# A change to a kernel

A Trainium2 kernel in raw Bass. Each change is traced through the code before it is run; then its result is given, and at the end why.

## The inputs

From the reference program:

~~~python
kernel_name = 'mk_adaln_ffn_d2_seqx_r8_6aba30'
~~~

The reference program's inputs, by name, type and shape:

~~~text
x: float32 [32, 32, 512]
itok_B_8_3872: int32 [32]
itok_Bx16_0_63: int32 [32, 16]
itok_B_207_1644: int32 [32]
L0_cond_log_dt: float32 [32]
L0_cond_C: float32 [32, 64, 2]
L0_cond_log_A_real: float32 [32, 64]
L0_cond_A_imag: float32 [32, 64]
L0_cond_D: float32 [32]
L0_ffn_base_w: float32 [512, 512]
L0_ffn_base_b: float32 [512]
L0_ffn_A: float32 [64, 512]
L0_ffn_B: float32 [16, 512, 64]
L0_ffn_router_w: float32 [16, 512]
L1_cond_Wq: float32 [4096, 512]
L1_cond_Wk: float32 [1024, 512]
L1_cond_Wv: float32 [1024, 512]
L1_cond_Wo: float32 [512, 4096]
L1_cond_q_norm_w: float32 [128]
L1_cond_k_norm_w: float32 [128]
L1_cond_k_cache: float32 [64, 32, 8, 128]
L1_cond_v_cache: float32 [64, 32, 8, 128]
L1_ffn_gate_w: float32 [8, 512]
L1_ffn_lora_A: float32 [8, 64, 512]
L1_ffn_lora_B: float32 [8, 512, 64]
~~~

## The kernel

This version passes the check below. Parts that the changes do not touch are left out, as marked.

~~~python
from contextlib import ExitStack
import numpy as np
import concourse.bass as bass
from concourse import mybir
ALU = mybir.AluOpType
ACT = mybir.ActivationFunctionType
AX_X = mybir.AxisListType.X
F32 = mybir.dt.float32
F32R = mybir.dt.float32r
I32 = mybir.dt.int32
U32 = mybir.dt.uint32
P = 128
B, S, HID = 32, 32, 512
TOK = B * S
NT = TOK // P
NJ = HID // P
# ... lines 17 to 20 left out
D, HQ, HK = 128, 32, 8
REP = HQ // HK
# ... lines 23 to 39 left out
C_FR = C_F + NJ
C_M = C_FR + NJ
# ... lines 42 to 47 left out
def constants():
# ... lines 49 to 51 left out
    for j in range(NJ):
# ... lines 53 to 58 left out
    half = np.arange(0, D, 2, dtype=np.float32) / np.float32(D)
# ... lines 60 to 65 left out
KB = 256
SLOT = 16 // 2 * KB
M_U, M_Y, M_BW, M_BT = 48 * KB, 64 * KB, 80 * KB, 88 * KB
# ... lines 69 to 71 left out
NCH = (HQ + 2 * HK) * D // 512
NROT = (HQ + HK) * D // 512 * NT
NST = NCH * NT
M_END = 114 * KB
def adaln_program(nc, x, len0, table, seqlens, log_dt, Cc, log_A, A_im, Dskip, base_w, base_b, ffnA, ffnB,
                  router_w, Wq, Wk, Wv, Wo, qnw, knw, k_cache, v_cache, gate_w, lora_A, lora_B, const, out, scratch):
    def dap(t, offset, dims):
        return bass.AP(t.tensor, offset, dims)
    kpad, kT, qT, knT, vn, woT, oT, x1d = (scratch(n, s) for n, s in (
        ("kpad", [S, KPAD]),
        ("kT", [PAGES * P, HK * PSIZE]),
        ("qT", [B, P, HQ * S]),
        ("knT", [B, P, HK * S]),
        ("vn", [B, S, HK * D]),
        ("woT", [HQ * D, HID]),
        ("oT", [B, P, HQ * S]),
        ("x1d", [TOK, HID]),
    ))
    with ExitStack() as ctx:
# ... lines 91 to 95 left out
        A_ = sb("A_", 64 * KB)
# ... lines 97 to 99 left out
        M_ = sb("M_", M_END)
        x1T = sb("x1T", NJ * TOK)
        small = sb("small", NJ * 152)
        leni = sb("leni", B, I32)
        lenf = sb("lenf", B)
        biasc = sb("biasc", NJ)
# ... lines 106 to 108 left out
        maskf = tabi[:, 0:NJ * B].bitcast(F32)
        maskr = tabi[:, NJ * B:2 * NJ * B].bitcast(F32)
# ... lines 111 to 114 left out
        PS = ctx.enter_context(nc.psum_tensor("PS", [P, 8 * 512], F32))
        def v(t, offset, *dims, p0=0, rows=P, dt=None):
            pitch = t[:, :].ap[0][0]
            return bass.AP(t, p0 * pitch + offset, [[pitch, rows], *[list(d) for d in dims]])
        def bank(k, cols=512, off=0, rows=P):
            return PS[0:rows, k * 512 + off:k * 512 + off + cols]
# ... lines 121 to 125 left out
        tp_act, tp_dve = sem("tp_act"), sem("tp_dve")
# ... lines 127 to 140 left out
        lx_ok, le_ok = sem("lx_ok"), sem("le_ok")
        rh_done, rh_cp, bc_done, z_ok = sem("rh_done"), sem("rh_cp"), sem("bc_done"), sem("z_ok")
# ... lines 143 to 156 left out
        wo_out, ot_out = sem("wo_out"), [sem("ot_out0"), sem("ot_out1")]
        hg_in = [sem("hg_in0"), sem("hg_in1")]
        hh_ok, hl_ok, hd_done = sem("hh_ok"), sem("hl_ok"), sem("hd_done")
        pt_done, pt_cp, o_done, o_cp = (sem(n) for n in ("pt_done", "pt_cp", "o_done", "o_cp"))
        at_cp = sem("at_cp")
        ha_done, ha_cp, ob_done, ob_cp, out_done = (sem(n) for n in ("ha_done", "ha_cp", "ob_done", "ob_cp", "out_done"))
        def raw(par, k, j, rows=P, t=None):
            return v(M_ if t is None else t, par * SLOT + k * 512 + j * P, [1, P], rows=rows)
        def slot_all(par, t=None):
# ... lines 166 to 177 left out
        def rows_of(w, first):
            return dap(w, first * 512, [[512, P], [P * 512, 4], [1, 512]])
        def dst_small(j):
            return small[:, j * 152:(j + 1) * 152]
        def wide(t, offset):
            return v(t, offset, [1, 512])
# ... lines 184 to 189 left out
        A_Z1, A_CT, A_RH, A_SM = 0, 40 * KB, 44 * KB, 48 * KB
# ... lines 191 to 196 left out
        M_OT, M_QT, M_QS = 56 * KB, 104 * KB, 33 * KB
        M_KS, RING = 16 * KB, 4
        A_OG, A_WG, M_HD, M_LA, M_LB = 0, 32 * KB, 16 * KB, 40 * KB, 48 * KB
# ... lines 200 to 202 left out
        def _(sp):
            sp.dma_start(v(A_, 0, [P, 2], [1, P], rows=16), dap(Cc, 0, [[P, 16], [16 * P, 2], [1, P]])).then_inc(par_in, 16)
            sp.dma_start(v(A_, 256, [NSTATE, 2], [1, NSTATE], rows=16), dap(log_A, 0, [[NSTATE, 16], [16 * NSTATE, 2], [1, NSTATE]])).then_inc(par_in, 16)
            sp.dma_start(v(A_, 384, [NSTATE, 2], [1, NSTATE], rows=16), dap(A_im, 0, [[NSTATE, 16], [16 * NSTATE, 2], [1, NSTATE]])).then_inc(par_in, 16)
            with nc.allow_non_contiguous_dma(reason="32 numbers"):
                sp.dma_start(v(A_, 512, [1, 2], rows=16), dap(log_dt, 0, [[1, 16], [16, 2]])).then_inc(par_in, 16)
            sp.dma_start(leni[:, :], dap(len0, 0, [[0, P], [1, B]])).then_inc(len_in, 16)
            sp.dma_start(v(stat, 0, [1, S], rows=1), dap(Dskip, 0, [[S, 1], [1, S]])).then_inc(d_in, 16)
# ... lines 211 to 214 left out
            def slot_experts(par, n, w, first, t=None):
                sp.wait_ge(tp_done, n * 4 - 4)
                for e in range(8):
                    sp.dma_start(v(M_ if t is None else t, par * SLOT + e * R0, [512, 4], [1, R0]),
                                 dap(w, (first + e) * HID * R0, [[R0, P], [P * R0, 4], [1, R0]])).then_inc(slot_in[par], 16)
# ... lines 220 to 224 left out
            sp.dma_start(v(A_, A_X, [HID, NT], [1, HID]), dap(x, 0, [[HID, P], [P * HID, NT], [1, HID]])).then_inc(x_in, 16)
            for i in range(2):
                slot_experts(i, 2 + i, ffnB, 8 * i)
            def key_load(i, half):
                slot(half, i * 2 + 4 + half,
                     dap(k_cache, i * (512 * HK * D) + half * 512, [[HK * D, P], [P * HK * D, 4], [1, 512]]))
            def key_store(i, half):
                sp.wait_ge(tp_act, i * 4 + (10 + 2 * half))
                sp.wait_ge(tp_dve, i * 4 + (10 + 2 * half))
                sp.dma_start(dap(kT, i * (16 * P * 256) + half * 128, [[256, P], [P * 256, 16], [1, 128]]),
# ... lines 235 to 241 left out
            def queries(b, par, first=False):
                if not first:
                    sp.wait_ge(kl_ok, b * HK - HK)
                sp.dma_start(v(M_, M_QT + par * HQ * S, [1, HQ * S]), dap(qT, b * (P * HQ * S), [[HQ * S, P], [1, HQ * S]])).then_inc(q_in[par], 16)
                sp.dma_start(v(A_, A_KT + par * KTB + L * HK, [1, HK * S]), dap(knT, b * (P * HK * S), [[HK * S, P], [1, HK * S]])).then_inc(q_in[par], 16)
                for s in range(NPP if first else KG, NPP):
                    page = sp.value_load(v(A_, A_TR + s + b * NPP, [1, 1], rows=1).bitcast(I32), min_val=0, max_val=PAGES - 1)
                    sp.dma_start(v(A_, A_KT + par * KTB + s * 256, [1, 256]),
                                 dap(kT, page * (P * 256), [[256, P], [1, 256]])).then_inc(q_in[par], 16)
            def chunk_load(par, n, c):
                w, first = (Wq, c) if not isinstance(c, int) or c < 8 else (Wk, c - 8) if c < 10 else (Wv, c - 10)
                slot(par, n, dap(w, first * (512 * 512), [[512, P], [P * 512, 4], [1, 512]]))
            def wo_load(n, c):
                slot(0, n, dap(Wo, c * 512, [[HQ * D, P], [P * HQ * D, 4], [1, 512]]))
# ... lines 256 to 259 left out
            sp.dma_start(dap(x1d, 0, [[HID, P], [P * HID, NT], [1, HID]]), v(A_, A_XT, [HID, NT], [1, HID])).then_inc(x1_out, 16)
            def pair_store(c, q):
# ... lines 262 to 266 left out
                if late:
                    dst = dap(vn, q * (2 * P * HK * D) + (c - 10) * 512, [[HK * D, P], [P * HK * D, 2], [1, 512]])
                elif isinstance(c, int) and c >= 8:
                    dst = dap(knT, q * (8 * P * HK * S) + (c - 8) * 128, [[HK * S, P], [P * HK * S, 8], [1, 128]])
                else:
                    dst = dap(qT, c * 128 + q * (8 * P * HQ * S), [[HQ * S, P], [P * HQ * S, 8], [1, 128]])
                src = v(M_, M_ST + (q % 2) * 1024, *(([512, 2], [1, 512]) if late else ([128, 8], [1, 128])))
                sp.dma_start(dst, src).then_inc(st_out[q % 2], 16)
            def chunk_moves(c, last, load, load_wo=None):
                if last is not None:
                    pair_store(last, 2)
                    pair_store(last, 3)
                    if not isinstance(last, int) or last < 8:
                        sp.wait_ge(wj_act, last * 6 + 10)
                        sp.wait_ge(wj_dve, last * 6 + 10)
                        sp.dma_start(dap(woT, last * (4 * D * HID), [[HID, P], [P * HID, 4], [1, HID]]),
# ... lines 283 to 301 left out
            slot(0, 32, rows_of(lora_A, 0), x1T)
            slot_experts(1, 33, lora_B, 0, x1T)
# ... lines 304 to 313 left out
            def new_values(b, par):
                t, o = VAL[par]
                sp.dma_start(v(t, o + 4096, [1, HK * D], rows=S), dap(vn, b * (S * HK * D), [[HK * D, S], [1, HK * D]])).then_inc(vn_in[par], 16)
            def outputs(b, par):
                sp.wait_ge(o_cp, b * HK + HK)
                sp.dma_start(dap(oT, b * (P * HQ * S), [[HQ * S, P], [1, HQ * S]]), v(M_, M_OT + par * HQ * S, [1, HQ * S])).then_inc(ot_out[par], 16)
# ... lines 320 to 327 left out
            with sp.Fori(1, B // 2) as i:
                for par in range(2):
                    b = i * 2 + par
                    queries(b, par)
                    sp.wait_ge(o_done, b * HK - HK)
                    outputs(i * 2 + (par - 2), par)
                    new_values(b, par)
            def heads(g, par):
                sp.dma_start(v(A_, A_WG + par * 2048, [HID, 4], [1, HID]),
                             dap(woT, g * (4 * D * HID), [[HID, P], [P * HID, 4], [1, HID]])).then_inc(hg_in[par], 16)
                sp.dma_start(v(A_, A_OG + par * 4096, [128, B - 2], [1, 128]),
# ... lines 339 to 355 stand in the diff
            sp.dma_start(v(M_, M_XB, [HID, NT], [1, HID]), dap(x1d, 0, [[HID, P], [P * HID, NT], [1, HID]])).then_inc(x1_back, 16)
            with sp.Fori(1, HQ // 8) as i:
                for par in range(2):
                    sp.wait_ge(hl_ok, i * 8 + (4 * par - 4))
                    heads(i * 2 + par, par)
                    heads_end(i * 2 + par, par)
            for t in range(NT):
                sp.wait_ge(ob_cp, t + 1)
                sp.dma_start(dap(out, t * P * HID, [[HID, P], [1, HID]]), v(M_, M_XB + t * HID, [1, HID])).then_inc(out_done, 16)
            sp.wait_ge(out_done, 16 * NT)
        @block.gpsimd
        def _(pool):
            pool.dma_start(cst[:, :], const).then_inc(cst_in, 16)
            with nc.allow_non_contiguous_dma(reason="a column of 512 numbers"):
                pool.dma_start(biasc[:, :], dap(base_b, 0, [[1, P], [P, NJ]])).then_inc(cst_in, 16)
            pool.dma_start(seqi[:, :], dap(seqlens, 0, [[0, P], [1, B]])).then_inc(seq_in, 16)
            pool.wait_ge(x_in, 16)
            for t in range(NT):
                nc.gpsimd.tensor_copy(v(M_, M_Y + t * HID, [P, NJ], [1, P]),
                                      v(A_, A_X + t * HID + P - 1, [P, NJ], [-1, P])).then_inc(xrev_ok, 1)
# ... lines 376 to 378 left out
            pool.dma_start(dap(kpad, 0, [[KPAD, S], [1, P - 1]]), zeros).then_inc(pad_out, 16)
            pool.wait_ge(taps_sb, 1)
            pool.dma_start(dap(kpad, P - 1, [[KR, KQ], [KPAD, S], [1, KR]]), v(A_, A_KQ, [KR, S], [1, KR], rows=KQ)).then_inc(taps_out, 16)
            pool.wait_ge(taps_out, 16)
            pool.wait_ge(pad_out, 16)
            for g in range(4):
                if g == 2:
                    pool.wait_ge(xt_done, NT)
                pool.dma_start(v(A_, g * 8 * 512, [512, 8], [1, 512]),
                               dap(kpad, g * 8 * KPAD, [[1, P], [KPAD, 8], [1, 512]])).then_inc(hank_in[g], 16)
            pool.wait_ge(conv_done, 8)
            pool.wait_ge(conv_cp, 8)
            pool.dma_start(tabi[:, :], dap(table, 0, [[0, P], [1, B * NPP]])).then_inc(tab_in, 16)
            pool.dma_start(v(A_, A_RP + 5 * 512, [1, D]), dap(qnw, 0, [[0, P], [1, D]])).then_inc(nw_in, 16)
            pool.dma_start(v(A_, A_RP + 5 * 512 + D, [1, D]), dap(knw, 0, [[0, P], [1, D]])).then_inc(nw_in, 16)
            with pool.Fori(0, NROT // 2) as i:
                for g in range(2):
                    pool.wait_ge(ab_ok, i * 2 + (g + 1))
                    nc.gpsimd.tensor_tensor(wide(x1T, X_RA + g * 512), wide(x1T, X_RA + g * 512),
                                            wide(x1T, X_RB + g * 512), ALU.add).then_inc(rot_ok, 1)
            pool.wait_ge(wo_out, 128)
            pool.dma_start(v(A_, A_TR, [1, B * NPP], rows=1).bitcast(I32), dap(table, 0, [[B * NPP, 1], [1, B * NPP]])).then_inc(tr_in, 16)
# ... lines 401 to 404 left out
            def gather_keys(b, par, first=False):
                if not first:
                    pool.wait_ge(kl_ok, b * HK - HK)
# ... lines 408 to 412 left out
                nc.gpsimd.tensor_tensor(stat[:, 61:62], cst[:, 0:1], cst[:, 0:1], ALU.add)
# ... lines 414 to 417 left out
            def gather_values(b, par, first=False):
                if not first:
                    pool.wait_ge(o_done, b * HK - HK)
                    nc.gpsimd.tensor_tensor(stat[:, 62:63], cst[:, 0:1], cst[:, 0:1], ALU.add)
# ... lines 422 to 439 left out
        def _(pe):
            def tp(o, i, rows=P):
                return nc.tensor.transpose(o, i, cst[0:rows, C_ID:C_ID + rows])
            def mm(o, l, r, start, stop):
                return nc.tensor.matmul(o, l, r, start=start, stop=stop)
            def slot_jobs(par, n, landed, small_slot=False, before=None, t=None):
                before = n if before is None else before
                pe.wait_ge(slot_in[par], landed)
                for j in range(4):
                    if before:
                        pe.wait_ge((tp_act, tp_dve)[j % 2], before * 2 - 1 + j // 2)
                    for k in range(2 if small_slot else 4):
                        rows = E0 + E1 if small_slot and k else P
                        last = tp(bank(j, rows, k * P), raw(par, k, j, rows, t), rows)
                    last.then_inc(tp_done, 1)
# ... lines 455 to 462 left out
            slot_jobs(0, 0, 64, small_slot=True)
            pe.wait_ge(taps_in, 1)
            for g in range(2):
                for hh in range(16):
                    o = bank(5 + g, KR, hh * KR, rows=KQ)
                    for c in range(2):
                        last = mm(o, v(A_, A_SR + c * 256 + hh * KQ, [1, KQ], p0=64 * g, rows=64),
                                  v(A_, A_EM + c * 768 + hh * NX, [1, KR], p0=64 * g, rows=64), c == 0, c == 1)
            last.then_inc(taps_ps, 1)
            slot_jobs(1, 1, 16)
            pe.wait_ge(tp_act, 4)
            pe.wait_ge(tp_dve, 4)
            pe.wait_ge(x_in, 16)
            for t in range(NT):
# ... lines 477 to 479 left out
                for j in range(NJ):
# ... lines 481 to 485 left out
                for j in range(NJ):
                    last = tp(bank(2 + q, P, j * P), v(M_, M_Y + t * HID + j * P, [1, P]))
# ... lines 488 to 490 left out
            for n, landed in ((2, 192), (3, 144)):
                slot_jobs(n % 2, n, landed)
            for h in range(S):
# ... lines 494 to 501 left out
                for d in range(NJ):
                    last = mm(bank(4 + g % 4, (NJ - d) * B, q * P + d * B),
                              v(A_, h * 512 + d * P, [1, P]),
                              v(M_, M_U + h * B, [TOK, NJ - d], [1, B]), d == 0, d == NJ - 1)
# ... lines 506 to 508 left out
            for t in range(NT):
                for j in range(NJ):
                    last = mm(bank(4, E0, t * E0), v(M_, M_Y + j * TOK + t * P, [1, P]),
                              v(small, j * 152 + P, [1, E0]), j == 0, j == NJ - 1)
            last.then_inc(lg_done, 1)
            for half in range(2):
                for j in range(NJ):
                    last = mm(bank(5 + half), v(small, j * 152, [1, P]),
                              v(M_, M_Y + j * TOK + half * 512, [1, 512]), j == 0, j == NJ - 1)
                last.then_inc(rh_done, 1)
            def weights_to_experts(n, e):
                pe.wait_ge(cw_ok, n + 1)
                for t in range(NT):
                    last = tp(bank(2 + t // 4, P, (t % 4) * P, rows=e), v(A_, A_SM + 14 * P + t * e, [1, e]))
# ... lines 523 to 528 stand in the diff
                for a in range(E0 // 2):
                    n = half * 8 + a
                    if n >= 2:
                        pe.wait_ge(z_ok, n - 1)
                    mm(bank(2 + n % 2), v(cst, C_S0 + a * P, [1, P], rows=E0),
                       v(A_, A_CT + half * 512, [1, 512], rows=E0), True, True).then_inc(bc_done, 1)
            for half in range(2):
                pe.wait_ge(z_ok, half * 8 + 8)
                for j in range(NJ):
                    n = half * 4 + j
                    if n == 0:
                        pe.wait_ge(rh_cp, 2)
# ... lines 541 to 548 stand in the diff
                    last.then_inc(y_done, 1)
                    if n == 0:
                        pe.wait_ge(z_ok, 16)
                    slot_jobs(n % 2, 4 + n, (208 if n % 2 == 0 else 152) + 8 * n)
            def weight_job(par, j, landed, act=None, dve=None):
                if j == 0:
                    pe.wait_ge(slot_in[par], landed)
                if act is not None:
                    pe.wait_ge(wj_act, act)
                    pe.wait_ge(wj_dve, dve)
                for k in range(4):
# ... lines 560 to 564 left out
            for t in range(NT):
                if t >= 2:
                    pe.wait_ge(r_cp, t - 1)
                for j in range(NJ):
                    last = tp(bank(6 + t % 2, P, j * P), v(x1T, j * TOK + t * P, [1, P]))
                last.then_inc(r_done, 1)
            pe.wait_ge(r_cp, NT)
            pe.wait_ge(tp_act, 24)
            pe.wait_ge(tp_dve, 24)
            pe.wait_ge(xl_ok, 1)
            def turn(s, g, first):
# ... lines 576 to 578 left out
                for a in range(4):
                    last = tp(bank(6 + g, P, a * P), v(x1T, X_RA + g * 512 + a * P, [1, P]))
                last.then_inc(rt_done, 1)
            def project_chunk(c, par):
                known = isinstance(c, int)
                base = blocks_before(c)
                for t in range(NT):
# ... lines 586 to 594 left out
                    for j in range(NJ):
                        xh, xl = (rounded(a + j * TOK + t * P, P) for a in (M_XH, M_XL))
                        wh, wl = (rounded(M_W[par] + a + j * 512) for a in (0, 8 * KB))
                        mm(bank(t % 4), xh, wh, j == 0, False)
                        mm(bank(t % 4), xh, wl, False, False)
                        last = mm(bank(t % 4), xl, wh, False, j == NJ - 1)
# ... lines 601 to 604 left out
                        b = base + max(0, t - 1)
                        weight_job(next_slot(c)[1], t, next_slot(c)[2], b, b)
                    if t >= 4 and (not known or c < 8):
                        b = (3, 4, 5, 5)[t - 4]
                        weight_job(0, t - 4, c * 16 + 288, base + b, base + (4 if t == 6 else b))
            project_chunk(0, 0)
            project_chunk(1, 1)
            with pe.Fori(1, 4) as i:
                project_chunk(i * 2, 0)
                project_chunk(i * 2 + 1, 1)
            for c in range(8, NCH):
# ... lines 616 to 625 stand in the diff
                n = i * 16 + u
                pe.wait_ge(kl_ok, n + 1)
                if not isinstance(n, int) or n >= 2:
                    pe.wait_ge(sm_ok, n - 1)
                qh, ql = (rounded(M_QS + (u % RING) * 2 * P + a, P) for a in (0, P))
                for o, first, cols in ((bank(2 * (u % 2), 9 * S, 512 - 9 * S), 0, 9 * S), (bank(2 * (u % 2) + 1, 8 * S), 9 * S, 8 * S)):
                    kh, kl = (rounded(M_KS + (u % RING) * 2 * KEYS + a + first, cols) for a in (0, KEYS))
                    mm(o, qh, kh, True, False)
                    mm(o, qh, kl, False, False)
                    last = mm(o, ql, kh, False, True)
                last.then_inc(s_done, 1)
# ... lines 637 to 644 left out
            def values(i, u):
                n = i * 16 + u
                par, h = (u // HK) % 2, u % HK
# ... lines 648 to 651 left out
                if not isinstance(n, int) or n >= 2:
                    pe.wait_ge(o_cp, n - 1)
                t, o = VAL[par]
                for c in range(5):
                    last = mm(bank(6 + u % 2, P), v(t, o + c * 1024 + h * D, [1, D]),
                              v(M_, M_P + (u % 2) * 640 + c * P, [1, P]), c == 0, c == 4)
                last.then_inc(o_done, 1)
            def two_batches(i):
                for u in range(16):
                    n = i * 16 + u
                    if not isinstance(n, int) or n + 2 < B * HK:
                        scores(i, u + 2)
                    turn(i, u)
                    if u >= 1:
                        values(i, u - 1)
                    elif not isinstance(i, int) or i >= 1:
                        values(i - 1, 15)
            scores(0, 0)
            scores(0, 1)
            two_batches(0)
            with pe.Fori(1, B // 2 - 1) as i:
# ... lines 673 to 679 stand in the diff
                for j in range(NJ):
                    for half in range(2):
                        o = bank(j * 2 + half)
                        mm(o, rounded(wh + j * P, P), rounded(oh + half * 512), start, False)
                        mm(o, rounded(wl + j * P, P), rounded(oh + half * 512), False, False)
                        last = mm(o, rounded(wh + j * P, P), rounded(ol + half * 512), False, stop)
                last.then_inc(hd_done, 1)
            project_head(0, 0, True, False)
            project_head(1, 1, False, False)
            with pe.Fori(1, HQ // 2 - 1) as i:
                for r in range(2):
                    project_head(i * 2 + r, r, False, False)
            project_head(HQ - 2, 0, False, False)
            project_head(HQ - 1, 1, False, True)
            pe.wait_ge(at_cp, 8)
            for t in range(NT):
                for j in range(NJ):
# ... lines 697 to 702 stand in the diff
                for a in range(E1 // 2):
# ... lines 704 to 713 stand in the diff
                half = t // 4
                pe.wait_ge(z_ok, 16 + half * 4 + 4)
                if t >= 2:
                    pe.wait_ge(ob_cp, t - 1)
                for a in range(E1 // 2):
                    last = mm(bank(6 + t % 2), v(A_, half * 2048 + a * 512 + (t % 4) * P, [1, P]),
                              v(M_, M_LB + a * 512, [1, 512]), a == 0, a == E1 // 2 - 1)
                last.then_inc(ob_done, 1)
        @block.scalar
        def _(act):
            def copy(o, i):
                return nc.scalar.activation(o, i, ACT.Copy)
            def even_jobs(n, dst):
                for j in (0, 2):
                    act.wait_ge(tp_done, n * 4 + j + 1)
                    copy(*dst(j)).then_inc(tp_act, 1)
            act.wait_ge(exp_arg, 1)
            nc.scalar.activation(v(A_, A_BIG + 4 * 768, [1, 768]), v(A_, A_BIG + 4 * 768, [1, 768]), ACT.Exp).then_inc(exp_ok, 1)
            act.wait_ge(sin_arg, 1)
            nc.scalar.activation(v(A_, A_BIG + 768, [1, 768]), v(A_, A_BIG + 3 * 768, [1, 768]), ACT.Sin).then_inc(sin_ok, 1)
            nc.scalar.activation(v(A_, A_BIG + 2 * 768, [1, 768]), v(A_, A_BIG + 3 * 768, [1, 768]), ACT.Sin, scale=0.5).then_inc(sin_ok, 1)
            even_jobs(0, lambda j: (dst_small(j), bank(j, 152)))
            act.wait_ge(taps_ps, 1)
            copy(v(A_, A_KQ, [1, S * KR], rows=KQ), v(PS, 5 * 512, [1, S * KR], rows=KQ)).then_inc(taps_cp, 1)
            even_jobs(1, lambda j: (wide(M_, M_BW + j * 512), bank(j)))
            for t in range(NT):
                act.wait_ge(xf_done, t + 1)
                copy(v(x1T, t * P, [TOK, NJ], [1, P]), v(PS, (t % 2) * 512, [P, NJ], [1, P])).then_inc(xf_cp, 1)
            for i in range(2):
                even_jobs(2 + i, lambda j: (wide(M_, M_BT + (4 * i + j) * 512), bank(j)))
            def stage_keys(m):
# ... lines 745 to 747 left out
                even_jobs(4 + m, lambda j: (v(A_, A_KS[half] + j * S, [128, 16], [1, S]), v(PS, j * 512, [S, 16], [1, S])))
            def exp_logits(n, e):
                act.wait_ge(lx_ok, n + 1)
                nc.scalar.activation(v(A_, A_SM + P, [1, NT * e]), v(A_, A_SM, [1, NT * e]), ACT.Exp).then_inc(le_ok, 1)
            for half in range(2):
                act.wait_ge(rh_done, half + 1)
                copy(wide(A_, A_RH + half * 512), bank(5 + half)).then_inc(rh_cp, 1)
            exp_logits(0, E0)
            act.wait_ge(rope_arg, 1)
            nc.scalar.activation(wide(A_, A_RP + 1024), wide(A_, A_RP), ACT.Sin).then_inc(rope_sin, 1)
            nc.scalar.activation(wide(A_, A_RP + 1536), wide(A_, A_RP), ACT.Sin, scale=0.5).then_inc(rope_sin, 1)
            for n in range(8):
                act.wait_ge(x1_ok, n + 1)
                o = (n % 4) * TOK + (n // 4) * 512
                copy(rounded(M_XH + o), wide(x1T, o)).then_inc(xh_ok, 1)
                stage_keys(n)
            def chunk_job(n, par, j):
                act.wait_ge(tp_done, n * 4 + (j + 1))
                copy(rounded(M_W[par] + j * 512), bank(4 + j % 2)).then_inc(wj_act, 1)
            for j in range(4):
                chunk_job(12, 0, j)
            for t in range(NT):
                act.wait_ge(r_done, t + 1)
                copy(wide(A_, A_XT + t * HID), bank(6 + t % 2)).then_inc(r_cp, 1)
            def project_chunk(c, par):
                known = isinstance(c, int)
                def normalise(s, g, b, early):
# ... lines 775 to 777 left out
                    for a in range(4):
                        last = nc.scalar.activation(v(x1T, X_XN + g * 512 + a * P, [1, P]), bank(b, P, a * P), ACT.Copy,
# ... lines 780 to 784 left out
                def turned(s, cc, t):
                    act.wait_ge(rt_done, s + 1)
                    stage_free(cc, t)
                    copy(v(M_, M_ST + ((t // 2) % 2) * 1024 + (t % 2) * 512, [P, 4], [S, 4], [1, S]),
                         v(PS, (6 + t % 2) * 512, [S, 4], [P, 4], [1, S])).then_inc(rt_cp, 1)
                for t in range(NT):
                    s, g = c * NT + t, t % 2
                    act.wait_ge(pj_done, s + 1)
                    if not known or s < NROT:
# ... lines 794 to 797 left out
                        for a in range(4):
                            last = nc.scalar.activation(v(x1T, X_JK + a * P, [1, P]), bank(t % 4, P, a * P), ACT.Square,
# ... lines 800 to 807 left out
                    if known and s >= NROT:
                        stage_free(c, t)
                        copy(wide(M_, M_ST + ((t // 2) % 2) * 1024 + (t % 2) * 512), bank(t % 4)).then_inc(v_cp, 1)
                    if t < 4 and not (known and c == NCH - 1):
                        chunk_job(next_slot(c)[0], 1 - par, t)
                    if t >= 4 and (not known or c < 8) and t % 2 == 0:
                        act.wait_ge(tp_done, c * 8 + (56 + t - 3))
                        copy(wide(A_, c * 2048 + (t - 4) * 512), bank(4)).then_inc(wj_act, 1)
            project_chunk(0, 0)
            project_chunk(1, 1)
            act.wait_ge(x1_out, 16)
            for half in range(2):
                act.wait_ge(kst_out[half], 64)
            with act.Fori(1, 4) as i:
                project_chunk(i * 2, 0)
# ... lines 823 to 830 stand in the diff
                par, h = (u // HK) % 2, u % HK
                known = isinstance(n, int)
                if h == 0:
                    ii = i + u // 16
                    act.wait_ge(k_in[par], ii * (16 * KG) + 16 * NPP)
                    act.wait_ge(q_in[par], ii * QIN + 32)
                if not known or n >= RING:
                    act.wait_ge(s_done, n - (RING - 1))
                copy(rounded(M_QS + (u % RING) * 2 * P, P), v(M_, M_QT + par * HQ * S + h * P, [1, P]))
                copy(rounded_blocks(M_KS + (u % RING) * 2 * KEYS, KEYS // S),
                     v(A_, A_KT + par * KTB + h * S, [256, KEYS // S], [1, S])).then_inc(kh_ok, 1)
# ... lines 842 to 846 left out
            def turned(i, u):
# ... lines 848 to 851 left out
                copy(v(M_, M_P + (u % 2) * 640, [1, 640]), v(PS, 4 * 512, [1, 640])).then_inc(pt_cp, 1)
            def output(i, u):
                u, i = (u, i) if u >= 0 else (u + 16, i - 1)
                par, h = (u // HK) % 2, u % HK
                act.wait_ge(o_done, i * 16 + u + 1)
                if h == 0 and not (isinstance(i, int) and i == 0):
                    act.wait_ge(ot_out[par], i * 16)
                copy(v(M_, M_OT + par * HQ * S + h * P, [1, P]), bank(6 + u % 2, P)).then_inc(o_cp, 1)
            def two_batches(i):
                known = isinstance(i, int)
                for u in range(16):
                    if not known or i * 16 + u + 1 < B * HK:
                        expo(i, u + 1)
                    if not known or i * 16 + u >= 2:
                        output(i, u - 2)
                    turned(i, u)
                    if not known or i * 16 + u + RING < B * HK:
                        split(i, u + RING)
            for u in range(RING):
                split(0, u)
            expo(0, 0)
            two_batches(0)
            with act.Fori(1, B // 2 - 1) as i:
                two_batches(i)
# ... lines 876 to 881 stand in the diff
                    act.wait_ge(hg_in[par], (g - par) * 24 + 48)
                if not first:
                    act.wait_ge(hd_done, m - 1)
                o = M_HD + r * 3072
                copy(rounded(o), wide(A_, A_WG + par * 2048 + hh * 512)).then_inc(hh_ok, 1)
                copy(rounded_blocks(o + 1024, B), v(A_, A_OG + par * 4096 + hh * S, [128, B], [1, S])).then_inc(hh_ok, 1)
            for par in range(2):
                for hh in range(4):
                    round_head(par, par, hh, par == 0 and hh < 2)
            with act.Fori(1, HQ // 8) as i:
                for par in range(2):
                    for hh in range(4):
                        round_head(i * 2 + par, par, hh)
            act.wait_ge(hd_done, HQ)
            for k in (0, 2, 4, 6):
                copy(wide(x1T, k * 512), bank(k)).then_inc(at_cp, 1)
            exp_logits(1, E1)
            for n in range(8):
# ... lines 900 to 906 stand in the diff
            ve = nc.vector
            def link(ins):
                steps[0] += 1
                ins.then_inc(chain, 1)
                dve.wait_ge(chain, steps[0])
            def stt(o, a, s, b, op0, op1):
                return ve.scalar_tensor_tensor(out=o, in0=a, scalar=s, in1=b, op0=op0, op1=op1)
            def tt(o, a, b, op):
                return ve.tensor_tensor(o, a, b, op)
            def ts(o, a, s1, op0, s2=None, op1=None):
                return ve.tensor_scalar(o, a, s1, s2, op0, op1) if op1 is not None else ve.tensor_scalar(o, a, s1, None, op0)
            def exp_exact(dst, src, n, t0):
                y, k, r, q, p2 = (v(A_, A_T + t0 + 32 * a, [1, n]) for a in range(5))
                link(ts(y, src, 1.4426950408889634, ALU.mult, MAGIC, ALU.add))
                link(ts(k, y, MAGIC, ALU.subtract, -126.0, ALU.max))
                link(stt(r, k, -LN2_HI, src, ALU.mult, ALU.add))
                link(stt(r, k, -LN2_LO, r, ALU.mult, ALU.add))
                link(ts(q, r, 1.0 / 5040, ALU.mult))
                for c in (1.0 / 720, 1.0 / 120, 1.0 / 24, 1.0 / 6, 0.5, 1.0):
                    link(stt(q, q, c, r, ALU.add, ALU.mult))
                link(ts(v(A_, A_T + t0 + 32 * 4, [1, n]).bitcast(I32), k, 127.0, ALU.add, float(2 ** 23), ALU.mult))
                link(stt(dst, q, 1.0, p2, ALU.add, ALU.mult))
            def reduce_phase(ph, y, r, done):
                link(ts(y, ph, INV_TWO_PI, ALU.mult, MAGIC, ALU.add))
                link(ts(y, y, MAGIC, ALU.subtract))
                link(stt(r, y, -TWO_PI_HI, ph, ALU.mult, ALU.add))
                link(stt(r, y, -TWO_PI_LO, r, ALU.mult, ALU.add))
# ... lines 934 to 963 left out
            link(stt(tmp(10), tmp(10), -2.0, tmp(11), ALU.mult, ALU.add))
# ... lines 965 to 970 left out
            link(tt(tmp(13), tmp(13), tmp(14), ALU.add))
            link(tt(tmp(14), ar, ar, ALU.mult))
            link(tt(tmp(15), pc(2), pc(2), ALU.mult))
            link(tt(tmp(14), tmp(14), tmp(15), ALU.add))
# ... lines 975 to 978 left out
            link(tt(tmp(15), tmp(15), tmp(16), ALU.add))
# ... lines 980 to 985 left out
            link(ts(big(2), big(2), -2.0, ALU.mult, 1.0, ALU.add))
# ... lines 987 to 999 left out
            link(tt(w0, w0, w1, ALU.add))
            ts(fni, w0, -1.0, ALU.mult).then_inc(taps_in, 1)
            def odd_jobs(n, dst):
                for j in (1, 3):
                    dve.wait_ge(tp_done, n * 4 + j + 1)
                    ve.tensor_copy(*dst(j)).then_inc(tp_dve, 1)
            odd_jobs(0, lambda j: (dst_small(j), bank(j, 152)))
# ... lines 1007 to 1009 left out
            for j in range(NJ):
# ... lines 1011 to 1015 left out
            tt(k0, k0, v(stat, 0, [1, S], rows=1), ALU.add).then_inc(taps_sb, 1)
            odd_jobs(1, lambda j: (wide(M_, M_BW + j * 512), bank(j)))
            for t in range(NT):
                dve.wait_ge(xt_done, t + 1)
                for j in range(NJ):
                    last = tt(v(M_, M_U + j * TOK + t * BT4, [1, BT4], [B, S]), v(PS, (2 + t % 2) * 512 + j * P, [S, BT4], [1, S]),
                              mk(NJ * B + j * B + t * BT4, [1, BT4], [0, S]), ALU.mult)
                last.then_inc(xr_cp, 1)
            for i in range(2):
                odd_jobs(2 + i, lambda j: (wide(M_, M_BT + (4 * i + j) * 512), bank(j)))
            def stage_keys(m):
# ... lines 1027 to 1029 left out
                odd_jobs(4 + m, lambda j: (v(A_, A_KS[half] + j * S, [128, 16], [1, S]), v(PS, j * 512, [S, 16], [1, S])))
            dve.wait_ge(xt_done, NT)
            for g in range(8):
                dve.wait_ge(conv_done, g + 1)
                for q in range(4):
                    last = tt(v(M_, M_Y + g * 4 + q, [TOK, NJ], [S, B]), v(PS, (4 + g % 4) * 512 + q * P, [B, NJ], [1, B]),
                              mk(0, [B, NJ], [1, B]), ALU.mult)
                last.then_inc(conv_cp, 1)
            def route(n, e, eps, scale):
# ... lines 1039 to 1045 left out
                tt(a3(0), lg, cb(2), ALU.subtract).then_inc(lx_ok, 1)
                dve.wait_ge(le_ok, n + 1)
                link(ve.tensor_reduce(c1(3), a3(1), AX_X, ALU.add))
# ... lines 1049 to 1052 left out
                link(stt(a3(6), a3(6), -64.0, num, ALU.mult, ALU.add))
                link(ve.tensor_reduce(c1(7), a3(6), AX_X, ALU.min))
                link(tt(a3(8), a3(6), cb(7), ALU.is_equal))
                link(stt(a3(9), a3(8), -2.0, a3(4), ALU.mult, ALU.add))
                link(ve.tensor_reduce(c1(10), a3(9), AX_X, ALU.max))
                link(tt(a3(11), a3(9), cb(10), ALU.is_equal))
                link(stt(a3(11), a3(11), -64.0, num, ALU.mult, ALU.add))
                link(ve.tensor_reduce(c1(12), a3(11), AX_X, ALU.min))
                link(tt(a3(11), a3(11), cb(12), ALU.is_equal))
                link(tt(a3(8), a3(8), a3(11), ALU.add))
                link(stt(c1(13), c1(5), eps, c1(10), ALU.add, ALU.add))
# ... lines 1064 to 1067 left out
                ve.tensor_copy(v(A_, A_CT, [1, TOK], rows=e), v(PS, 2 * 512, [1, TOK], rows=e)).then_inc(ct_cp, 1)
            route(0, E0, 1e-6, 0.5)
            dve.wait_ge(rh_cp, 2)
            for half in range(2):
                for a in range(E0 // 2):
                    n = half * 8 + a
                    dve.wait_ge(bc_done, n + 1)
                    tt(wide(A_ if half else M_, (A_Z1 if half else M_U) + a * 512), bank(2 + n % 2),
                       wide(A_, A_RH + half * 512), ALU.mult).then_inc(z_ok, 1)
# ... lines 1077 to 1079 left out
            for q in range(4):
                r = dict(p0=S * q, rows=S)
                link(ts(v(idxv, 0, [1, B * 4], **r), v(tabi, q, [4, B * 4], **r), float(PSIZE), ALU.mult, v(cst, C_S, [1, 1], **r), ALU.add))
                link(ve.tensor_copy(v(stat, 40, [1, NT], **r), v(seqi, q, [4, NT], **r)))
            ts(tabi[:, :], tabi[:, :], float(P), ALU.mult, cst[:, C_P:C_P + 1], ALU.add).then_inc(idx_ok, 1)
            link(ts(stat[:, 40:40 + NT], stat[:, 40:40 + NT], cst[:, C_S:C_S + 1], ALU.add))
            link(ve.tensor_copy(seqf[:, :], seqi[:, :]))
            rp = lambda a: v(A_, A_RP + a * 512, [64, NT], [1, 64])
            rw = lambda a: wide(A_, A_RP + a * 512)
# ... lines 1089 to 1095 left out
            link(ts(rw(3), rw(3), -2.0, ALU.mult, 1.0, ALU.add))
# ... lines 1097 to 1104 left out
            for n in range(8):
                dve.wait_ge(y_done, n + 1)
                o = wide(x1T, (n % 4) * TOK + (n // 4) * 512)
                stt(o, bank(4 + n % 4), biasc[:, n % 4:n % 4 + 1], o, ALU.add, ALU.add).then_inc(x1_ok, 1)
# ... lines 1109 to 1121 left out
            for j in range(NJ):
                last = tt(rounded(M_XL + j * TOK, TOK), v(x1T, j * TOK, [1, TOK]), rounded(M_XH + j * TOK, TOK).bitcast(F32),
                          ALU.subtract)
            last.then_inc(xl_ok, 1)
            def project_chunk(c, par):
                known = isinstance(c, int)
                def factors(s, g, early):
# ... lines 1129 to 1131 left out
                    ts(ms, ms, 1.0 / D, ALU.mult, EPS, ALU.add).then_inc(ms_ok, 1)
# ... lines 1133 to 1141 left out
                    stt(y, z, 1.5, y, ALU.add, ALU.mult).then_inc(nf_ok, 1)
                def rotate(s, g, t, early, keys):
# ... lines 1144 to 1148 left out
                    tt(v(x1T, X_RA + g * 512, [P, 4], [1, P]), v(x1T, X_XN + g * 512, [P, 4], [1, P]),
                       v(M_, tb, [0, 4], [1, P]), ALU.mult)
                    for a in range(2):
                        last = tt(v(x1T, X_RB + g * 512 + 64 * a, [P, 4], [1, 64]), v(x1T, X_XN + g * 512 + 64 - 64 * a, [P, 4], [1, 64]),
                                  v(M_, tb + P + 64 * a, [0, 4], [1, 64]), ALU.mult)
                    last.then_inc(ab_ok, 1)
                for t in range(NT):
# ... lines 1156 to 1162 left out
                    if t >= 4 and (not known or c < 8) and t % 2 == 1:
                        dve.wait_ge(tp_done, c * 8 + (56 + t - 3))
                        ve.tensor_copy(wide(A_, c * 2048 + (t - 4) * 512), bank(5)).then_inc(wj_dve, 1)
            project_chunk(0, 0)
            project_chunk(1, 1)
            dve.wait_ge(x1_out, 16)
            for half in range(2):
                dve.wait_ge(kst_out[half], 64)
            with dve.Fori(1, 4) as i:
                project_chunk(i * 2, 0)
# ... lines 1173 to 1180 stand in the diff
            ve.memset(bank(5, P), 0.0).then_inc(pz_ok, 1)
            dve.wait_ge(tp_done, 128)
            mrow = v(M_, M_MR, [1, KEYS])
            def split(i, u):
                par, h = (u // HK) % 2, u % HK
                dve.wait_ge(kh_ok, i * 16 + u + 1)
                o = M_QS + (u % RING) * 2 * P
                tt(rounded(o + P, P), v(M_, M_QT + par * HQ * S + h * P, [1, P]), rounded(o, P).bitcast(F32), ALU.subtract)
                o = M_KS + (u % RING) * 2 * KEYS
                tt(rounded_blocks(o + KEYS, KEYS // S), v(A_, A_KT + par * KTB + h * S, [256, KEYS // S], [1, S]),
                   rounded_blocks(o, KEYS // S).bitcast(F32), ALU.subtract).then_inc(kl_ok, 1)
            def mask_min(i, u):
                g, k, n = u % 2, (u // HK) % 2, i * 16 + u
# ... lines 1194 to 1197 left out
                if u % HK == 0:
                    ts(mrow, v(cst, C_POS, [1, KEYS]), seqc[:, k:k + 1], ALU.is_ge, FAR, ALU.mult).then_inc(mrow_ok, 1)
                    dve.wait_ge(mrow_ok, i * 2 + u // HK + 1)
# ... lines 1201 to 1204 left out
                ve.tensor_tensor_reduce(v(M_, M_S + g * KEYS, [1, KEYS]), v(PS, g * 1024 + 512 - 9 * S, [1, KEYS]), mrow, 1.0, 3.0e38,
                                        ALU.add, ALU.min, stat[:, g:g + 1]).then_inc(sm_ok, 1)
# ... lines 1207 to 1213 left out
            def two_batches(i):
                known = isinstance(i, int)
                for u in range(16):
                    if not known or i * 16 + u + 1 < B * HK:
                        mask_min(i, u + 1)
                    normalise(i, u)
                    if not known or i * 16 + u + RING - 1 < B * HK:
                        split(i, u + RING - 1)
            for u in range(RING - 1):
                split(0, u)
            mask_min(0, 0)
            two_batches(0)
# ... lines 1226 to 1231 stand in the diff
                tt(rounded(o + 512), wide(A_, A_WG + par * 2048 + hh * 512), rounded(o).bitcast(F32), ALU.subtract)
                dve.wait_ge(hh_ok, m * 2 + 2)
                tt(rounded_blocks(o + 2048, B), v(A_, A_OG + par * 4096 + hh * S, [128, B], [1, S]),
                   rounded_blocks(o + 1024, B).bitcast(F32), ALU.subtract).then_inc(hl_ok, 1)
            for par in range(2):
                for hh in range(4):
                    split_head(par, par, hh)
            with dve.Fori(1, HQ // 8) as i:
                for par in range(2):
                    for hh in range(4):
                        split_head(i * 2 + par, par, hh)
            dve.wait_ge(hd_done, HQ)
            for k in (1, 3, 5, 7):
                ve.tensor_copy(wide(x1T, k * 512), bank(k)).then_inc(at_cp, 1)
            route(1, E1, 0.0, 1.0)
            for n in range(8):
                half, a = n // 4, n % 4
                dve.wait_ge(bc_done, 16 + n + 1)
                dve.wait_ge(ha_cp, n + 1)
                tt(wide(A_, half * 2048 + a * 512), bank(2 + n % 2), wide(A_, A_RH + (n % 2) * 512), ALU.mult).then_inc(z_ok, 1)
            dve.wait_ge(x1_back, 16)
            for t in range(NT):
                dve.wait_ge(ob_done, t + 1)
                o = wide(M_, M_XB + t * HID)
                tt(o, bank(6 + t % 2), o, ALU.add).then_inc(ob_cp, 1)
_INS = ['x', 'itok_B_8_3872', 'itok_Bx16_0_63', 'itok_B_207_1644', 'L0_cond_log_dt', 'L0_cond_C', 'L0_cond_log_A_real',
        'L0_cond_A_imag', 'L0_cond_D', 'L0_ffn_base_w', 'L0_ffn_base_b', 'L0_ffn_A', 'L0_ffn_B', 'L0_ffn_router_w',
        'L1_cond_Wq', 'L1_cond_Wk', 'L1_cond_Wv', 'L1_cond_Wo', 'L1_cond_q_norm_w', 'L1_cond_k_norm_w',
        'L1_cond_k_cache', 'L1_cond_v_cache', 'L1_ffn_gate_w', 'L1_ffn_lora_A', 'L1_ffn_lora_B']
SCRATCH_KIND = "Internal"
def kernel(**inputs):
    import concourse.bacc as _bacc
    from concourse.bass_utils import run_bass_kernel_spmd as _run
    nc = _bacc.Bacc("TRN2", target_bir_lowering=False, num_devices=1)
    arrays, args = {}, []
    for name, a in [*((n, inputs[n]) for n in _INS), ("const", constants())]:
        a = np.ascontiguousarray(a)
        arrays[f"in_{name}"] = a
# ... lines 1270 to 1276 left out
~~~

## The check

Each version is built for the chip and then run in the instruction-level simulator with its race detector on. The run must end, and the outputs must be finite and agree with the reference within bounds. A version can fail by a data race, a semaphore race, a deadlock, NaN or inf, wrong values, a read of memory that it has not written, or a refusal by the build. The simulator fills memory that was never written with NaN and refuses most reads of bytes that still belong to an earlier tile. The race detector takes semaphore waits and drains, with what follows from them, as order. Queue order serves between TensorE's matmuls and transposes, except in the row-tile case below; on another engine it does not order a compute instruction's write after an earlier compute instruction's read, whatever the distance. It also counts as data races, when nothing orders them, two engines on one PSUM bank and 32-partition quadrant, reads included; two matmuls from different row tiles of one tiling mode into one bank and quadrant; and two Pool instructions in which different Q7 cores both read or both write the same 16 partitions, the cores being counted from each operand's start partition. A wait on an engine's compute instruction covers its earlier compute instructions. Most reads of SBUF or PSUM bytes last written under another tensor's name are refused, padding included.

## Change 1, to the kernel above

~~~diff
--- before.py
+++ after.py
@@ -339,17 +339,14 @@
                              dap(oT, g * 128, [[HQ * S, P], [P * HQ * S, B - 2], [1, 128]])).then_inc(hg_in[par], 16)
             def heads_end(g, par):
                 sp.dma_start(v(A_, A_OG + par * 4096 + 128 * (B - 2), [128, 2], [1, 128]),
-                             dap(oT, g * 128 + (B - 2) * P * HQ * S, [[HQ * S, P], [P * HQ * S, 2], [1, 128]])).then_inc(hg_in[par], 16)
+                             v(M_, M_OT + g * 128, [HQ * S, 2], [1, 128])).then_inc(hg_in[par], 16)
             sp.wait_ge(wo_out, 128)
             for par in range(2):
                 sp.wait_ge(ot_out[par], 16 * (B // 2 - 1))
             sp.wait_ge(kl_ok, B * HK)
             sp.wait_ge(o_done, B * HK - HK)
             heads(0, 0)
-            outputs(B - 2, 0)
-            outputs(B - 1, 1)
-            for par in range(2):
-                sp.wait_ge(ot_out[par], 16 * (B // 2))
+            sp.wait_ge(o_cp, B * HK)
             heads_end(0, 0)
             heads(1, 1)
             heads_end(1, 1)
@@ -523,6 +520,12 @@
                 last.then_inc(ct_done, 1)
             pe.wait_ge(tp_act, 8)
             pe.wait_ge(tp_dve, 8)
+            def base_product(half, j):
+                for i in range(NJ):
+                    mm(bank(4 + j), v(M_, M_BW + i * 512 + j * P, [1, P]), v(M_, M_Y + i * TOK + half * 512, [1, 512]), i == 0, False)
+            base_product(0, 3)
+            pe.wait_ge(lx_ok, 1)
+            base_product(0, 0)
             weights_to_experts(0, E0)
             pe.wait_ge(ct_cp, 1)
             for half in range(2):
@@ -541,8 +544,8 @@
                     if n >= 4:
                         pe.wait_ge(x1_ok, n - 3)
                     o = bank(4 + n % 4)
-                    for i in range(NJ):
-                        mm(o, v(M_, M_BW + i * 512 + j * P, [1, P]), v(M_, M_Y + i * TOK + half * 512, [1, 512]), i == 0, False)
+                    if n not in (0, 3):
+                        base_product(half, j)
                     for a in range(E0 // 2):
                         last = mm(o, v(M_, M_BT + a * 512 + j * P, [1, P]),
                                   v(A_ if half else M_, (A_Z1 if half else M_U) + a * 512, [1, 512]), False, a == E0 // 2 - 1)
@@ -616,10 +619,6 @@
                 project_chunk(c, c % 2)
             pe.wait_ge(sc_ok, NROT)
             pe.wait_ge(v_cp, NST - NROT)
-            slot_jobs(0, 32, 432, before=12, t=x1T)
-            slot_jobs(1, 33, 496, before=13, t=x1T)
-            pe.wait_ge(tp_act, 28)
-            pe.wait_ge(tp_dve, 28)
             pe.wait_ge(rt_cp, NROT)
             pe.wait_ge(pz_ok, 1)
             def scores(i, u):
@@ -673,7 +672,11 @@
                 two_batches(i)
             two_batches(B // 2 - 1)
             values(B // 2 - 1, 15)
+            slot_jobs(0, 32, 432, before=12, t=x1T)
+            slot_jobs(1, 33, 496, before=13, t=x1T)
             pe.wait_ge(o_cp, B * HK)
+            pe.wait_ge(tp_act, 28)
+            pe.wait_ge(tp_dve, 28)
             def project_head(m, r, start, stop):
                 pe.wait_ge(hl_ok, m + 1)
                 wh, wl, oh, ol = (M_HD + r * 3072 + a for a in (0, 512, 1024, 2048))
@@ -697,6 +700,13 @@
                     last = mm(bank(4, E1, t * E1), v(x1T, j * TOK + t * P, [1, P]),
                               v(small, j * 152 + P + E0, [1, E1]), j == 0, j == NJ - 1)
             last.then_inc(lg_done, 1)
+            def ranks(n):
+                for j in range(NJ):
+                    last = mm(bank(5 + n % 2), v(M_, M_LA + j * 512 + (n % 4) * P, [1, P]),
+                              v(x1T, j * TOK + (n // 4) * 512, [1, 512]), j == 0, j == NJ - 1)
+                last.then_inc(ha_done, 1)
+            ranks(0)
+            ranks(1)
             weights_to_experts(1, E1)
             pe.wait_ge(ct_cp, 2)
             for half in range(2):
@@ -704,10 +714,7 @@
                     n = half * 4 + a
                     if n >= 2:
                         pe.wait_ge(z_ok, 16 + n - 1)
-                    for j in range(NJ):
-                        last = mm(bank(4 + n % 2), v(M_, M_LA + j * 512 + a * P, [1, P]),
-                                  v(x1T, j * TOK + half * 512, [1, 512]), j == 0, j == NJ - 1)
-                    last.then_inc(ha_done, 1)
+                        ranks(n)
                     mm(bank(2 + n % 2), v(cst, C_S0 + a * P, [1, P], rows=E1),
                        v(A_, A_CT + half * 512, [1, 512], rows=E1), True, True).then_inc(bc_done, 1)
             for t in range(NT):
@@ -823,8 +830,6 @@
                 project_chunk(i * 2 + 1, 1)
             for c in range(8, NCH):
                 project_chunk(c, c % 2)
-            even_jobs(32, lambda j: (wide(M_, M_LA + j * 512), bank(j)))
-            even_jobs(33, lambda j: (wide(M_, M_LB + j * 512), bank(j)))
             QIN = 16 * (2 + NPP - KG)
             def split(i, u):
                 n = i * 16 + u
@@ -876,6 +881,8 @@
             two_batches(B // 2 - 1)
             output(B // 2 - 1, 14)
             output(B // 2 - 1, 15)
+            even_jobs(32, lambda j: (wide(M_, M_LA + j * 512), bank(j)))
+            even_jobs(33, lambda j: (wide(M_, M_LB + j * 512), bank(j)))
             def round_head(g, par, hh, first=False):
                 m, r = g * 4 + hh, hh % 2
                 if hh == 0:
@@ -900,7 +907,7 @@
                 act.wait_ge(ha_done, n + 1)
                 if n >= 2:
                     act.wait_ge(z_ok, 16 + n - 1)
-                copy(wide(A_, A_RH + (n % 2) * 512), bank(4 + n % 2)).then_inc(ha_cp, 1)
+                copy(wide(A_, A_RH + (n % 2) * 512), bank(5 + n % 2)).then_inc(ha_cp, 1)
         @block.vector
         def _(dve):
             steps = [0]
@@ -1173,8 +1180,6 @@
                 project_chunk(i * 2 + 1, 1)
             for c in range(8, NCH):
                 project_chunk(c, c % 2)
-            odd_jobs(32, lambda j: (wide(M_, M_LA + j * 512), bank(j)))
-            odd_jobs(33, lambda j: (wide(M_, M_LB + j * 512), bank(j)))
             dve.wait_ge(rt_cp, NROT)
             dve.wait_ge(v_cp, NST - NROT)
             dve.wait_ge(wj_act, 64)
@@ -1226,6 +1231,8 @@
             with dve.Fori(1, B // 2 - 1) as i:
                 two_batches(i)
             two_batches(B // 2 - 1)
+            odd_jobs(32, lambda j: (wide(M_, M_LA + j * 512), bank(j)))
+            odd_jobs(33, lambda j: (wide(M_, M_LB + j * 512), bank(j)))
             def split_head(g, par, hh):
                 m, o = g * 4 + hh, M_HD + (hh % 2) * 3072
                 dve.wait_ge(hh_ok, m * 2 + 1)
~~~

### Trace

1. Hunks in order.
 - SP: `heads_end` takes batches 30 and 31 from `M_OT` in SBUF instead of DRAM `oT`. The last two `outputs` and their `ot_out` waits go, and `sp.wait_ge(o_cp, B * HK)` comes in.
 - PE: `base_product(half, j)` writes bank 4+j. (0,3) and (0,0) are issued early, the latter after `lx_ok` 1. The later loop skips n 0 and 3.
 - PE: slot jobs 32 and 33, with the waits `tp_act`/`tp_dve` 28, move from before attention to after it (banks 0-3).
 - PE: `ranks(n)` writes bank 5+n%2 (was 4+n%2). n=0 and 1 go ahead of `weights_to_experts`, and the others stay in the loop.
 - ACT: even jobs 32/33 move after the outputs, and the rank copy reads bank 5+n%2.
 - DVE: odd jobs 32/33 move after the last `two_batches`.

2. `M_OT` as a source. `output` writes `M_OT + par * HQ * S + h * P` for h 0..7, so each parity fills 1024 columns. The new source `v(M_, M_OT + g * 128, [HQ * S, 2], [1, 128])` takes columns g*128 of parity 0 (batch 30) and parity 1 (batch 31). The former DRAM image held exactly those columns, and the shape is [128, 2, 128] on both sides. `o_cp` 256 covers all 256 copies.

3. Semaphores of that hunk. The loop i=1..15 stores batches 0..29, so each `ot_out` reaches 15*16 = 240. The remaining SP wait is 16*15 = 240, and ACT's highest wait is `i*16` = 240 at i=15. `hg_in` still gains 48 per head group. These counts hold.

4. Could `M_OT` (56-64 KB) be overwritten while later groups read it? `M_HD` spans 16-40 KB (two 3072-element blocks), `M_LA` 40-48, `M_LB` 48-56. `M_XB` receives `x1_back` before the last groups, and its address is on a left-out line, so this cannot be decided from the printed text. Nothing printed touches the region.

5. Early base products. Does bank 7 have an open reader at `base_product(0, 3)`? It was last read by the convolution at g=7, which writes `M_Y`. The logits read `M_Y` on PE earlier, although the wait that enforces this is on a left-out line. `M_BW` and jobs 0-3 are covered by `tp_act` and `tp_dve` 8, just above. Bank 7 gets no other matmul until n=3 completes the group, so the partial sum survives.

6. `base_product(0, 0)` reuses the logits bank 4. The wait on `lx_ok` 1 follows `tt(a3(0), lg, cb(2), ALU.subtract).then_inc(lx_ok, 1)`, after which the printed route lines work on `a3`, `c1` and `num`. DVE reaches `lx_ok` from `lg_done` without needing later PE work, so there is no cycle. Rank banks 5 and 6 of the base phase stay behind `rh_cp` 2 before n=1 and n=2. For n=4, `x1_ok` 1 still precedes bank 4's rewrite; for n=7, `x1_ok` 4 precedes bank 7's.

7. Moved slot jobs. Job 32 waits `tp_act` 23/24, already reached. Job 33 waits 25/26, given by job 32's own copies. ACT is past `output(15, 15)` and DVE past its last `two_batches`, so both can serve `tp_done` 129..136. SP's load of job 33 waits `tp_done` 128, which job 31 supplies. DVE's `tp_done` 128 is also met without jobs 32/33. No deadlock.

8. Banks 0-3 for those jobs. They held the scores, read by the DVE mask reduction that raises `sm_ok`. The last `values` needs probabilities made from the last reduction, so it sits behind it through `turn`; those waits are on left-out lines. Before `project_head` takes all eight banks, `tp_act` 28 and `tp_dve` 28 drain the jobs and `o_cp` 256 drains banks 6 and 7. `x1T` is rewritten only after `hd_done`, behind the transposes. This part stands on printed lines.

9. Ranks, first trips. Before them `at_cp` 8 closes all project banks. `ranks(0)` writes bank 5, `ranks(1)` bank 6; the logits sit in bank 4. ACT copies bank 5, then bank 6. At n=2 PE waits `z_ok` 17, meaning the product of n=0 is done; DVE waited `ha_cp` 1 for that, so bank 5 is free. A middle trip, n=5: `z_ok` 20 means product 3 done, so copy 3 from bank 6 is done. Inside the loop the double buffer is sound.

10. Ranks, last trips, and what follows on PE. At n=7 PE waits `z_ok` 16+7-1 = 22, so product 5 and copy 5 are done. It then issues `ranks(7)` into bank 5+1 = 6, raising `ha_done` to 8, and the broadcast into bank 3. The loop ends. The next code is `for t in range(NT)` with `half = t // 4` and `pe.wait_ge(z_ok, 16 + half * 4 + 4)`. For t=0 that is 20, and PE has already seen 22. The `ob_cp` wait applies only to t>=2. So `mm(bank(6 + t % 2), ...)` at t=0 writes bank 6 with start=True at once.

11. Is ACT's copy of n=7 ordered before that write? ACT waits `ha_done` 8 and `z_ok` 22, then reads `bank(5 + n % 2)` = bank 6 and raises `ha_cp` 8. The only PE event that would imply `ha_cp` 8 is `z_ok` 24, first asked for at t=4. Between `ranks(7)` and the t=0 output product PE waits for nothing that ACT's read produces. Formerly the rank banks were 4 and 5, disjoint from output banks 6 and 7. Copy 7 and the t=0 write are therefore unordered on one PSUM bank, all four quadrants. The Trainium skill's PSUM page says such an access pair, if the two overlap, is not arbitrated and gives wrong data or an error.

12. Weighing. The bank 6 conflict is present on every schedule, because no wait relates the two accesses. Wrong values in expert block 7 would be a consequence. The unseen `M_XB` address is only a possibility. The forecast is a data race: PE's output product at t=0 in bank 6 against ACT's copy of rank block 7.

Verdict before the run: it fails with a data race (chance of passing: 4 in 100).

### Result

The version failed with a data race.

~~~text
PsumBankConflict: PSUM bank conflict (core 0): Activation READ(PS) and the earlier PE WRITE(PS) both use PSUM bank 6, partitions 0-31, and nothing orders them: the earlier instruction is PE instruction #7409 and engine Activation is only synchronized with PE instructions through #7404.
Prior Instruction I-4884 :  PE Matmult out=[dt.float32@PS_set+3072:[[4096, 128], [1, 512]]] in=[dt.float32@M__set+13824:[[29184, 128], [1, 512]], dt.float32@A__set+1536:[[16384, 128], [1, 128]]] start_tensor_calc=False stop_tensor_calc=True tile_size=(128, 128) tile_position=(0, 0)  update:S[ob_done]++1
Current Instruction I-6809 : ACT Activation wait:S[z_ok]>=22 out=[dt.float32@A__set+11776:[[16384, 128], [1, 512]]] in=[dt.float32@PS_set+3072:[[4096, 128], [1, 512]], 0, 1, 0] func=ActivationFunctionType.Copy  update:S[ha_cp]++1
~~~

## Trying a fix

Step 11 found it: PS+3072 is bank 6; PE's write is the t=0 product (A_+1536, M_+13824: a=3), ACT's read with z_ok>=22 is copy n=7. PE needs ha_cp 8 before that write; a wait keeps the new rank banks.

~~~diff
--- before.py
+++ after.py
@@ -718,4 +718,5 @@
                     mm(bank(2 + n % 2), v(cst, C_S0 + a * P, [1, P], rows=E1),
                        v(A_, A_CT + half * 512, [1, 512], rows=E1), True, True).then_inc(bc_done, 1)
+            pe.wait_ge(ha_cp, 8)
             for t in range(NT):
                 half = t // 4
~~~

ha_cp ends at exactly 8, and its last increment follows ACT's read of bank 6, so the t=0 write is ordered after it. ACT needs only ha_done 8, already issued by PE, and z_ok 22, already seen there, so no cycle arises. Bank 7 is untouched by ranks. The remaining risk is a later fault or wrong values from the SBUF source or early base products; both read soundly where printed. Chance of passing: 90 in 100.

The patched version passed the check.

The run confirms that one wait on `ha_cp` 8 orders bank 6; the patched version was not run on a chip. It cures the fault and adds no more order than bank 6 needs at t=0. It gives up the overlap of the t=0 and t=1 output products with the last rank copy. The printed code shows no second place to mend. The pass tests the other hunks together, none of them alone.

## Why change 1 failed

The waits inside this loop order PE after rank copies 0 to 5 only, not after those of the last two trips. The first write by another engine's later code into the same bank and quadrant must be ordered after its last reader, for example by a wait of its own or by one that implies it. Before the change the rank banks were disjoint from the output banks, so no such wait was needed. The Trainium skill's PSUM page says that overlapping accesses of this kind are not arbitrated: error 1004 and wrong reads. A chip could go wrong in that way if the two overlap.

The trace in hindsight. The forecast before the run was right, and steps 10 and 11 decided it. One statement in step 11 is false: "The only PE event that would imply `ha_cp` 8 is `z_ok` 24, first asked for at t=4". PE's `ob_cp` 1 at t=2 comes sooner: DVE raises `ob_cp` after its eighth product, which waited `ha_cp` 8. So the bank 6 write at t=2 was already ordered, and only the one at t=0 was exposed. Steps 4, 5 and 8 left doubts on left-out lines (the address of `M_XB`, the wait after the convolution, the waits in `turn` and `values`). The patched version keeps those parts unchanged and passed, so the simulator found no fault there.

To carry over. When a double-buffered PSUM pair is moved to other banks, list which later code writes the new banks, and check that the first write into each bank is ordered after that bank's last reader, since the in-loop waits may cover only earlier trips.
